# A change to a kernel

A Trainium2 kernel in raw Bass for eight cores. Each change is traced through the code before it is run; then its result is given, and at the end why.

## The inputs

From the reference program:

~~~python
kernel_name = 'mk_conv_seq_d2_conv_nchw512_594d44'
~~~

The reference program's inputs, by name, type and shape, before any split over the cores:

~~~text
x: float32 [8, 512, 32, 32]
L0_conv_w_qkv: float32 [1536, 512]
L0_conv_w_proj: float32 [512, 512]
L0_conv_gamma: float32 [512]
L0_conv_beta: float32 [512]
L1_conv_norm_w: float32 [512]
L1_conv_norm_b: float32 [512]
L1_conv_qkv_w: float32 [1536, 512]
L1_conv_qkv_b: float32 [1536]
L1_conv_proj_w: float32 [512, 512]
L1_conv_proj_b: float32 [512]
~~~

## The kernel

This version passes the check below. Parts that the changes do not touch are left out, as marked.

~~~python
import math
from contextlib import ExitStack
import concourse.bass as bass
import concourse.mybir as mybir
import numpy as np
F32 = mybir.dt.float32
F16 = mybir.dt.float16
ALU = mybir.AluOpType
ACT = mybir.ActivationFunctionType
AX = mybir.AxisListType
CORES = 8
LAYERS = 2
P = 128
HALF = 64
COLS = 512
GROUP = 64
EPS = 1e-5
WEIGHT_SCALE = 16.0
# ... lines 19 to 22 left out
OPEN_MAX_SLOTS = (0, 4)
# ... lines 24 to 27 left out
TURN_SLOTS = (None, (14, 16), (13, 15), (10, 11))
V_SLOTS = ((16, 25), (16, 30), (18, 30))
LAST_V_SLOTS = (0, 5)
HELD = ((0, 1), (1, 1), (2, 0))
HELD_SLOTS = (14, 28)
# ... lines 33 to 42 stand in the diff
X1_BIAS_SLOTS = {11: 0, 13: 1, 15: 2, 17: 3}
SUM_SLOTS = {2: 0, 3: 1, 5: 2, 7: 3}
LAST_SUM_SLOTS = {29: (0,), 30: (1,), 31: (2, 3)}
OPEN_WEIGHT_ACTS = {6: 0, 8: 1, 11: 2, 13: 3}
OPEN_WEIGHT_MAXIMA = {3: 0, 8: 1, 9: 2, 10: 3}
# ... lines 48 to 62 left out
def build_program():
    C, N = 512, 1024
    CT = C // P
    PAIRS = CT
    MT = N // P
    NH = N // COLS
    QT = COLS // P
    PW = 3 * P
    ATT = PAIRS * SLOTS
    UNITS = ATT // MT
    RING = 4
    EXP_SCALE = float(HALF) ** -0.5 / WEIGHT_SCALE ** 2
    UNSCALE = 1.0 / WEIGHT_SCALE ** 2
    SHIFT_BONUS = math.log(HEADROOM) / EXP_SCALE / SHIFT_UNIT
    VW, VL = 136, 72
    assert (MT, NH, 2 * NH * MT) == (8, 2, SLOTS)
# ... lines 79 to 84 left out
    items = []
    for L in range(LAYERS):
        items += [("v", L, 0, 1)]
        for p in range(PAIRS):
            if p < PAIRS - 1:
                items += [("qk", L, p + 1, k) for k in range(4)]
            else:
                items += [("v", L, p, 1)]
            if p:
                items += [("turn", L, p - 1, half) for half in range(NH)]
            if p < PAIRS - 1:
                items += [("v", L, p + 1, half) for half in range(2 if p < PAIRS - 2 else 1)]
        items += [("turn", L, PAIRS - 1, half) for half in range(NH)]
    INDEX = {item: n for n, item in enumerate(items)}
    PROJ_INDEX = {it: n for n, it in enumerate(PROJ_ORDER)}
    ACT_READ = {it: n + 1 for n, it in enumerate(i for i in ACT_READS if i[0] != "turn")}
    DVE_READ = {it: n + 1 for n, it in enumerate(i for i in DVE_READS if i[0] in ("cross", "square"))}
# ... lines 102 to 106 left out
    for L in range(LAYERS):
# ... lines 108 to 169 left out
    SIDE = [side_slots(p) for p in range(PAIRS)]
# ... lines 171 to 181 left out
    OPEN_ACT = [{it: n for n, it in enumerate(acts)} for acts in open_acts]
    open_lows = [(Q0, 0), (K0, 0), (K1, 0)]
    open_rests = [(K0, 1), (Q0, 1), (K1, 1), (Q1, 0), (Q1, 1), "v"]
    OPEN_REST = {it: n for n, it in enumerate(open_rests)}
    ACTS, LOWS, RESTS = len(open_acts[0]), len(open_lows), len(open_rests)
    WEIGHTS = {(*at, t): (name, k) for at, name, slots in WEIGHT_SETS for k, t in enumerate(slots)}
    in_time = [((QKV, 0, p), k) for p in range(2) for k in range(CT)] + [WEIGHTS[at] for at in sorted(WEIGHTS)]
    W_DONE = {it: n + 1 for n, it in enumerate(in_time)}
    LOWS_AT = {(*at, *place): (name, k) for (at, name, _), places in zip(WEIGHT_SETS, LOW_SLOTS)
               for k, place in enumerate(places)}
    assert [LOWS_AT[at] for at in sorted(LOWS_AT)] == in_time[2 * CT:]
    with ExitStack() as ctx:
        def sb(name, shape, dt):
            return ctx.enter_context(nc.sbuf_tensor(name, shape, dt))
        def bank(name):
            return ctx.enter_context(nc.psum_tensor(name, [P, COLS], F32))
        def sem(name):
            return ctx.enter_context(nc.semaphore(name))
        w_hi = sb("w_hi", [P, CT, 4 * C], F16)
        w_lo = sb("w_lo", [P, CT, 4 * C], F16)
# ... lines 202 to 204 left out
        x_hi = sb("x_hi", [P, CT, N], F16)
        x_lo = sb("x_lo", [P, CT, N], F16)
        q_a = sb("q_a", [P, 2, 2, N], F16)
        q_b = sb("q_b", [P, 2, 2, N], F16)
        k_a = sb("k_a", [P, 2, 2, N], F16)
        k_b = sb("k_b", [P, 2, 2, N], F16)
        v = sb("v", [P, 2, MT, 2, VW], F16)
        p_f32 = sb("p_f32", [P, RING, 2 * COLS], F32)
        p_hi = sb("p_hi", [P, 2, MT, COLS], F16)
        p_lo = sb("p_lo", [P, 2, MT, COLS], F16)
# ... lines 215 to 217 left out
        o_hi = sb("o_hi", [P, CT, N], F16)
        o_lo = sb("o_lo", [P, CT, N], F16)
        o_hi_f32, o_lo_f32 = (t[:, :, :].rearrange("p c n -> p (c n)").bitcast(F32) for t in (o_hi, o_lo))
        open_whole = {it: o_hi_f32[:, n * COLS:(n + 1) * COLS] for n, it in enumerate((Q0, Q1, K0, K1))}
# ... lines 222 to 225 left out
        group_mean = sb("group_mean", [P, P], F32)
        params = sb("params", [P, 8 * CT], F32)
        no_bias = sb("no_bias", [P, 1], F32)
        qkv_bias, proj_bias = params[:, 0:3 * CT], params[:, 3 * CT:4 * CT]
        gain = (params[:, 4 * CT:5 * CT], params[:, 6 * CT:7 * CT])
        offset = (params[:, 5 * CT:6 * CT], params[:, 7 * CT:8 * CT])
        maxes = sb("maxes", [P, 2, 2, MT], F32)
        shift_rows = sb("shift_rows", [MT, 3, P], F16)
        recip = sb("recip", [P, 2, QT], F32)
        x_sums = sb("x_sums", [P, 2, CT], F32)
        late = sb("late", [P, NH, 7, CT], F32)
        early = sb("early", [P, 5, CT], F32)
# ... lines 238 to 244 stand in the diff
        norm_b = [sb(f"norm_b{n}", [P, CT], F32) for n in range(2)]
        norm_a_unscaled = sb("norm_a_unscaled", [P, CT], F32)
        res_bias = sb("res_bias", [P, CT], F32)
        minus_half = sb("minus_half", [P, CT], F32)
        s_bank = [bank("s_bank0"), bank("s_bank1")]
        o_bank = [bank("o_bank0"), bank("o_bank1")]
        m_bank = [bank("m_bank0"), bank("m_bank1"), o_bank[1]]
        g_bank = [bank("g_bank0"), bank("g_bank1")]
        open_bank = [{Q0: o_bank[0], Q1: o_bank[1], K0: g_bank[0], K1: g_bank[1], "v": s_bank[1]},
                     {Q0: o_bank[0], Q1: s_bank[1], K0: g_bank[0], K1: g_bank[1], "v": o_bank[1]}]
        x_loaded = [[sem(f"x_loaded{nh}_{k}") for k in range(CT)] for nh in range(NH)]
        w_loaded = [sem(f"w_loaded{k}") for k in range(CT)]
# ... lines 257 to 262 stand in the diff
        open_made, open_act, open_low, open_rest = sem("open_made"), sem("open_act"), sem("open_low"), sem("open_rest")
        g_made, g_high, g_free = sem("g_made"), sem("g_high"), sem("g_free")
        proj_made, act_read, dve_read = sem("proj_made"), sem("act_read"), sem("dve_read")
        q_copied = [sem(f"q_copied{h}") for h in range(2)]
        k_copied = [sem(f"k_copied{h}") for h in range(2)]
        max_made, max_read = sem("max_made"), sem("max_read")
        rows_joined = sem("rows_joined")
        shift_placed = [sem("shift_placed0"), sem("shift_placed1")]
        late_shift_placed = sem("late_shift_placed")
        s_made, p_made, p_rest, p_rest_last = sem("s_made"), sem("p_made"), sem("p_rest"), sem("p_rest_last")
        o_made, o_recip, o_read = sem("o_made"), sem("o_recip"), sem("o_read")
        links = sem("links")
        x1_made, h_made, x1_biased = sem("x1_made"), sem("h_made"), sem("x1_biased")
        h_made_act = sem("h_made_act")
        x_squared, x_summed = sem("x_squared"), sem("x_summed")
        early_ready, early_made, late_ready, late_made = (sem(name) for name in ("early_ready", "early_made", "late_ready",
                                                                                 "late_made"))
        var_ready = [sem(f"var_ready{n}") for n in range(2)]
        rstd_ready = [sem(f"rstd_ready{n}") for n in range(2)]
        norm_ready = sem("norm_ready")
        out_ready, stored = sem("out_ready"), sem("stored")
# ... lines 284 to 288 left out
        def sums_bank(u):
            return o_bank[u == UNITS - 1]
        def half_cols(nh):
            return slice(nh * COLS, (nh + 1) * COLS)
# ... lines 293 to 296 left out
        def proj_bank(L, ot, nh):
            first = INDEX[("turn", L, PAIRS - 1, 1)] % 2
            if nh:
                return (m_bank[0:2] + s_bank)[ot]
# ... lines 301 to 312 left out
        def bias(L, column, rows=slice(0, P)):
            return qkv_bias[rows, column:column + 1] if L else no_bias[rows, :]
# ... lines 315 to 326 left out
        def _(sp):
# ... lines 328 to 331 left out
            def place_shift(L, p, h, part=None):
# ... lines 333 to 335 left out
                if part is not None:
                    t0, t1, slot = part * QT, (part + 1) * QT, 2 * part
                row = q_b[r:r + 1, p % 2, h, t0 * P:t1 * P].rearrange("o (a n) -> o a n", a=t1 - t0)
                done = late_shift_placed if part == 1 else shift_placed[h]
                sp.dma_start(row, shift_rows[0:t1 - t0, slot, :]).then_inc(done, 16)
            def open_layer(L):
                for what, h in ((K1, 0), (K1, 1), (Q1, 0), (Q1, 1)):
                    sp.wait_ge(open_act, L * ACTS + OPEN_ACT[L][("high", what, h)] + 1)
# ... lines 344 to 346 left out
            def load_x(k, nh):
                sp.dma_start(x_f32[:, k, half_cols(nh)], x[k * P:(k + 1) * P, half_cols(nh)]).then_inc(x_loaded[nh][k], 16)
# ... lines 349 to 394 left out
            for n, (ot, nh) in enumerate(PROJ_ORDER):
                sp.wait_ge(out_ready, n + 1)
                sp.dma_start(out[ot * P:(ot + 1) * P, half_cols(nh)], y[:, ot, half_cols(nh)]).then_inc(stored, 16)
            sp.wait_ge(stored, 16 * CT * NH)
        @block.gpsimd
        def _(pool):
            steps = [0]
            def step(ins):
                steps[0] += 1
                ins.then_inc(const_step, 1)
                pool.wait_ge(const_step, steps[0])
            step(pool.memset(no_bias[:, :], 0.0))
            step(pool.memset(ident[:, :], 0.0))
            step(pool.affine_select(out=ident[:, :], in_=ident[:, :], compare_op=ALU.not_equal, fill=1.0, base=0,
                                    pattern=[[-1, P]], channel_multiplier=1))
            step(pool.memset(row_max, 0.0))
            step(pool.memset(group_mean[:, :], 0.0))
# ... lines 412 to 417 stand in the diff
                    r = shift_row(h)
                    step(pool.memset(k_b[own(1 - h), st, h, :], 0.0))
                    step(pool.memset(k_b[r:r + 1, st, h, :], SHIFT_UNIT))
                    step(pool.memset(q_b[own(1 - h), st, h, :], 0.0))
                step(pool.memset(v[:, st, :, :, HALF:HALF + 1], 1.0))
                pool.engine_nop().then_inc(const_ready, 1)
            def low_parts(L):
                for j in range(POOL_RESTS):
                    u, mt = (2 * j) // MT, (2 * j) % MT
                    pool.wait_ge(p_made, L * ATT + 2 * j + 2)
                    pool.tensor_tensor(p_lo[:, u % 2, mt:mt + 2, :],
                                       p_f32[:, j % RING, :].rearrange("p (t n) -> p t n", t=2),
                                       p_hi[:, u % 2, mt:mt + 2, :], ALU.subtract).then_inc(p_rest, 1)
            def open_layer(L):
                for n, it in enumerate(open_rests):
                    what = it if it == "v" else it[0]
                    if n:
                        pool.wait_ge(open_rest, L * RESTS + n)
                    pool.wait_ge(open_act, L * ACTS + max(OPEN_ACT[L][("whole", what)],
                                                          OPEN_ACT[L][("high", "v") if it == "v" else ("high", *it)]) + 1)
                    if it == "v":
                        ins = pool.tensor_tensor(v[:, 0, 0:QT, :, VL:VL + HALF],
                                                 open_whole["v"].rearrange("p (m h d) -> p m h d", m=QT, h=2),
                                                 v[:, 0, 0:QT, :, 0:HALF], ALU.subtract)
                    else:
                        (which, nh), h = open_part(what), it[1]
                        upper, lower, rows = ((q_a, q_b, own(h)), (k_a, k_a, own(1 - h)))[which]
                        ins = pool.tensor_tensor(lower[rows, 0, h, half_cols(nh)], open_whole[what][own(h), :],
                                                 upper[own(h), 0, h, half_cols(nh)], ALU.subtract)
                    ins.then_inc(open_rest, 1)
                pool.wait_ge(open_rest, (L + 1) * RESTS)
            def root(n):
                pool.wait_ge(var_ready[n], 1)
# ... lines 451 to 457 stand in the diff
            open_layer(0)
            low_parts(0)
            for n in range(2):
                root(n)
            for k in range(CT):
                x_rest(k)
# ... lines 464 to 467 left out
        def _(pe):
            def qkv_terms(p, which, k, cols):
                wh, wl = w_hi[:, k, qkv_cols(p, which)], w_lo[:, k, qkv_cols(p, which)]
                return [(wh, x_hi[:, k, cols]), (wh, x_lo[:, k, cols]), (wl, x_hi[:, k, cols])]
# ... lines 472 to 477 left out
            def proj_terms(ot, nh, c0, c1):
                cols, terms = half_cols(nh), []
                for c in range(c0, c1):
                    wh, wl = w_hi[:, c, proj_cols(ot)], w_lo[:, c, proj_cols(ot)]
                    terms += [(wh, o_hi[:, c, cols]), (wh, o_lo[:, c, cols]), (wl, o_hi[:, c, cols])]
                return terms
            def claim(item):
                n = INDEX[item]
                if n >= 2:
                    pe.wait_ge(*free(items[n - 2]))
            def products(item, k0=0, k1=None):
                what, L, a, b = item
                g = bank_of(item)
                areas = [g[:, :]]
                if what == "qk":
                    terms = [t for k in range(CT) for t in qkv_terms(a, b // 2, k, half_cols(b % 2))]
                elif what == "v":
# ... lines 495 to 504 left out
            def maximum(item):
                what, L, p, h, *rest = item
# ... lines 507 to 509 left out
                m = m_bank[MAX_BANK[n]]
                if what == "shift":
# ... lines 512 to 524 left out
            def proj_read(L, ot, nh):
                if L:
                    pe.wait_ge(out_ready, PROJ_INDEX[ot, nh] + 1)
                else:
                    pe.wait_ge(act_read, ACT_READ["y", ot, nh])
            def turn(L, p, half):
# ... lines 531 to 534 left out
                pe.wait_ge(o_read, L * UNITS + 4 * p + 3 + half)
# ... lines 536 to 539 left out
            def scores(L, T):
# ... lines 541 to 561 left out
                pe.matmul(s[:, :], k_b[:, st, h, keys], q_b[:, st, h, half_cols(nh)], start=False, stop=True)\
                    .then_inc(s_made, 1)
            def weighted_sum(L, u, q):
                p, h, buf = u // 4, (u // 2) % 2, u % 2
                st, o, U = p % 2, sums_bank(u), L * UNITS + u
                if q == 0:
                    pe.wait_ge(p_rest, L * POOL_RESTS + (MT // 2) * (u + 1))
                    if u:
                        pe.wait_ge(o_read, U)
# ... lines 571 to 583 left out
            def last_sum(L, mt):
                p, u = PAIRS - 1, UNITS - 1
# ... lines 586 to 592 left out
                for q in range(QT):
# ... lines 594 to 599 left out
                    ins = pe.matmul(o[:, c:c + HALF + 1], lo, v[:, st, mt, h, 0:HALF + 1], start=False, stop=last,
                                    skip_group_check=True)
                if mt == MT - 1:
                    ins.then_inc(o_made, 1)
            def open_products(L, it, k):
                which, nh = open_part(it)
                terms = qkv_terms(0, which, k, half_cols(nh))
                for n, term in enumerate(terms):
# ... lines 608 to 611 left out
            def open_layer(L):
                for k in range(CT):
                    pe.wait_ge(w_low, W_DONE[(QKV, L, 0), k])
                    pe.wait_ge(*x_split(L, k, 0))
                    if k == 0 and L:
                        pe.wait_ge(o_read, L * UNITS)
# ... lines 618 to 623 stand in the diff
                    for k in range(run):
                        last = pe.matmul(open_bank[L]["v"][:, j * P:(j + 1) * P], *terms[j * run + k], start=(k == 0),
                                         stop=(k == run - 1))
                    if j == QT - 1:
                        last.then_inc(open_made, 1)
# ... lines 629 to 642 left out
                else:
                    for j in range(QT):
                        first_values(j)
                    pe.wait_ge(x1_made, len(X1_ORDER))
# ... lines 647 to 663 left out
                rest = range(2 * QT, 2 * MT - OPEN_MAX_SLOTS[1])
                for n in rest:
                    maximum(("max", L, 0, 0, *OPEN_MAXIMA[1][n - 2 * QT]))
                    a = size // 2 + (n - rest.start) * (size // 2) // len(rest)
                    products(("v", L, 0, 1), a, size // 2 + (n + 1 - rest.start) * (size // 2) // len(rest))
            def attend(L):
                for p in range(PAIRS):
                    maxes, side, _ = SIDE[p]
                    for t in range(SLOTS):
# ... lines 673 to 684 left out
                        if p and t in TURN_SLOTS[p]:
                            turn(L, p - 1, TURN_SLOTS[p].index(t))
                        if p == PAIRS - 1 and t == LATE_TURN_SLOT:
                            turn(L, p, 0)
                        for it, k0, k1 in side[t]:
# ... lines 690 to 693 left out
                            if it[0] == "held":
                                if it[1:] == HELD[0] and k0 == 0:
                                    pe.wait_ge(w_low, W_DONE[(PROJ, L), CT - 1])
                                    pe.wait_ge(*free(("turn", L, PAIRS - 2, 1)))
# ... lines 698 to 703 left out
                        if p == PAIRS - 1:
                            for q in LATE_SUM_SLOTS.get(t, ()):
                                weighted_sum(L, UNITS - 2, q)
# ... lines 707 to 709 left out
            def close(L):
# ... lines 711 to 717 left out
                pe.wait_ge(*free(("turn", L, PAIRS - 1, 0)))
                project(L, 2, 0, part, whole)
                project(L, 3, 0, 0, whole)
                turn(L, PAIRS - 1, 1)
# ... lines 722 to 726 left out
                for n, (ot, nh) in enumerate(PROJ_ORDER[2:]):
                    if n == 1:
                        pe.wait_ge(*free(("turn", L, PAIRS - 1, 1)))
                    project(L, ot, nh, part if nh else 0, whole)
            def early_means():
                pe.wait_ge(early_ready, 1)
                pe.wait_ge(o_read, UNITS)
# ... lines 734 to 748 stand in the diff
        @block.scalar
        def _(act):
            def weights_high(name, k):
                target, source = weight_parts(name, k, w_hi)
                act.activation(target, source, ACT.Copy, scale=WEIGHT_SCALE).then_inc(w_high, 1)
# ... lines 754 to 762 left out
            def open_layer(L):
                for n, (what, it, *h) in enumerate(open_acts[L]):
# ... lines 765 to 768 left out
                    if it == "v":
                        target = open_whole["v"] if what == "whole" else v[:, 0, 0:QT, :, 0:HALF]
                        if what == "high":
# ... lines 772 to 774 left out
                        ins = act.activation(target, source, ACT.Copy)
                    else:
                        which, nh = open_part(it)
                        rows = own(h[0]) if h else slice(0, P) if it == Q1 else own(1)
                        target = (q_a, k_a)[which][rows, 0, h[0], half_cols(nh)] if h else open_whole[it][rows, :]
                        ins = act.activation(target, source[rows, :], ACT.Identity, bias=bias(L, which * CT, rows))
                    ins.then_inc(open_act, 1)
                evict(("v", L, 0, 1))
            def evict(item):
                what, L, a, b = item
                act.wait_ge(g_made, INDEX[item] + 1)
                g, cols = bank_of(item), half_cols(b % 2)
                if what == "qk":
                    which, st = b // 2, a % 2
                    for h in range(2):
                        last = act.activation((q_a, k_a)[which][own(h), st, h, cols], g[own(h), :], ACT.Identity,
                                              bias=bias(L, which * CT + a, own(h)))
                    last.then_inc(g_high, 1)
                elif what == "v":
                    act.activation(v[:, a % 2, 4 * b:4 * b + 4, :, 0:HALF],
                                   g[:, :].rearrange("p (m h d) -> p m h d", m=4, h=2), ACT.Copy).then_inc(g_high, 1)
                elif what == "turn":
                    act.activation(o_hi[:, a, cols], g[:, :], ACT.Identity, bias=bias(L, 2 * CT + a)).then_inc(g_high, 1)
            def exps(L, T):
                u, j, G = T // MT, T // 2, L * ATT + T
                U, s = L * UNITS + u, s_bank[T % 2]
# ... lines 801 to 805 left out
                act.activation(p_f32[:, j % RING, half_cols(T % 2)], s[:, :], ACT.Exp, scale=EXP_SCALE)
# ... lines 807 to 823 left out
            def add_bias(k):
                act.activation(x_f32[:, k, :], x_f32[:, k, :], ACT.Identity, bias=res_bias[:, k:k + 1])\
                    .then_inc(x1_biased, 1)
            def copy_y(ot, nh):
                act.wait_ge(proj_made, PROJ_INDEX[ot, nh] + 1)
                act.wait_ge(x_squared, ot + 1)
                if (ot, nh) in CROSS_FIRST:
                    act.wait_ge(dve_read, DVE_READ["cross", ot, nh])
                act.activation(y[:, ot, half_cols(nh)], proj_bank(0, ot, nh)[:, :], ACT.Identity, scale=UNSCALE,
                               bias=no_bias[:, :], accum_out=late[:, nh, 1, ot:ot + 1]).then_inc(act_read, 1)
            def square_y(ot, nh):
                act.wait_ge(act_read, ACT_READ["y", ot, nh])
                act.activation(x_lo[:, ot, half_cols(nh)], y[:, ot, half_cols(nh)], ACT.Square,
                               accum_out=late[:, nh, 2, ot:ot + 1]).then_inc(act_read, 1)
            def close(L):
                evict(("turn", L, PAIRS - 1, 0))
                if L:
                    evict(("turn", L, PAIRS - 1, 1))
                    return
                for what, ot, *nh in ACT_READS:
                    if what == "turn":
                        evict(("turn", L, PAIRS - 1, 1))
                    elif what == "y":
                        copy_y(ot, *nh)
                    else:
                        square_y(ot, *nh)
            def x_round(k, nh):
                act.wait_ge(norm_ready, 1)
# ... lines 852 to 864 stand in the diff
                split_x(k, 0)
            for k in range(CT):
                split_x(k, 1)
            act.wait_ge(const_ready, 1)
            open_layer(0)
            attend(0)
# ... lines 871 to 879 stand in the diff
            close(1)
        @block.vector
        def _(dve):
            def weights_low(name, k):
                high, source = weight_parts(name, k, w_hi)
                target, _ = weight_parts(name, k, w_lo)
                dve.wait_ge(w_high, W_DONE[name, k])
                dve.scalar_tensor_tensor(out=target, in0=source, scalar=WEIGHT_SCALE, in1=high, op0=ALU.mult,
                                         op1=ALU.subtract).then_inc(w_low, 1)
            def qk_low(L, p, which, nh, h, source):
                upper, lower, rows = ((q_a, q_b, own(h)), (k_a, k_a, own(1 - h)))[which]
                c, cols = which * CT + p, half_cols(nh)
                return dve.scalar_tensor_tensor(out=lower[rows, p % 2, h, cols], in0=source[own(h), :],
                                                scalar=bias(L, c, own(h)), in1=upper[own(h), p % 2, h, cols],
                                                op0=ALU.add, op1=ALU.subtract)
            def v_low(p, half, source):
                return dve.tensor_tensor(v[:, p % 2, 4 * half:4 * half + 4, :, VL:VL + HALF],
                                         source[:, :].rearrange("p (m h d) -> p m h d", m=4, h=2),
                                         v[:, p % 2, 4 * half:4 * half + 4, :, 0:HALF], ALU.subtract)
            def evict(item):
                what, L, a, b = item
                g, cols = bank_of(item), half_cols(b % 2)
                dve.wait_ge(g_high, HIGHS[item] + 1)
                if what == "qk":
                    for h in range(2):
                        last = qk_low(L, a, b // 2, b % 2, h, g)
                elif what == "v":
                    last = v_low(a, b, g)
                else:
                    last = dve.scalar_tensor_tensor(out=o_lo[:, a, cols], in0=g[:, :], scalar=bias(L, 2 * CT + a),
                                                    in1=o_hi[:, a, cols], op0=ALU.add, op1=ALU.subtract)
                last.then_inc(g_free, 1)
            def read_maximum(item):
                what, L, p, h, *rest = item
                n = MAX_INDEX[item]
                dve.wait_ge(max_made, n + 1)
                m = m_bank[MAX_BANK[n]]
                if what == "shift":
                    tiles, slot = (MT, h) if p or h else (QT, 2 * rest[0])
                    dve.tensor_scalar(shift_rows[0:tiles, slot, :], m[0:tiles, 0:P], -1.0 / SHIFT_UNIT, SHIFT_BONUS,
                                      ALU.mult, ALU.add).then_inc(max_read, 1)
                else:
                    nt, mh = rest
                    dve.tensor_reduce(maxes[:, h, mh, nt:nt + 1], m[:, :], AX.X, ALU.max).then_inc(max_read, 1)
            def join_rows(item):
                _, L, p, h, part = item
# ... lines 926 to 930 left out
            def divide(L, u):
                h, nh, U, p = (u // 2) % 2, u % 2, L * UNITS + u, u // 4
                dve.wait_ge(o_made, U + 1)
                if u % 4 == 0 and U:
                    dve.wait_ge(g_made, INDEX[("turn", L, p - 1, 1) if p else ("turn", L - 1, PAIRS - 1, 1)] + 1)
                o = sums_bank(u)[:, 0:QT * (HALF + 1)].rearrange("p (q d) -> p q d", d=HALF + 1)
                dve.reciprocal(recip[:, u % 2, :], o[:, :, HALF]).then_inc(o_recip, 1)
                dve.wait_ge(o_recip, U + 1)
                dve.tensor_tensor(o_pair[:, nh * QT:(nh + 1) * QT, own(h)], o[:, :, 0:HALF],
                                  recip[:, u % 2, :].unsqueeze(2).to_broadcast([P, QT, HALF]), ALU.mult)\
                    .then_inc(o_read, 1)
# ... lines 942 to 960 left out
            def attend(L):
                for p in range(PAIRS):
                    maxes_at, _, evictions = SIDE[p]
                    for t in range(SLOTS):
# ... lines 965 to 983 left out
                        if L == 0 and p == X_SUM_PAIR and t in X_SUM_SLOTS:
                            k = X_SUM_SLOTS[t]
                            dve.tensor_reduce(x_sums[:, 0, k:k + 1], x_f32[:, k, :], AX.X, ALU.add).then_inc(x_summed, 1)
# ... lines 987 to 990 left out
            def last_rest(L, T):
                u, j = T // MT, T // 2
                dve.wait_ge(p_made, L * ATT + T + 1)
                dve.tensor_tensor(p_lo[:, u % 2, T % MT, :], p_f32[:, j % RING, half_cols(T % 2)],
                                  p_hi[:, u % 2, T % MT, :], ALU.subtract).then_inc(p_rest_last, 1)
            def square_of_y(ot, nh):
                dve.wait_ge(act_read, ACT_READ["y", ot, nh])
                cols = half_cols(nh)
                dve.scalar_tensor_tensor(out=x_lo[:, ot, cols], in0=y[:, ot, cols], scalar=1.0, in1=y[:, ot, cols], op0=ALU.mult, op1=ALU.mult,
                                         accum_out=late[:, nh, 2, ot:ot + 1])
                dve.engine_nop().then_inc(dve_read, 1)
            def x_times_y(ot, nh):
                cols = half_cols(nh)
# ... lines 1004 to 1006 left out
                else:
                    dve.wait_ge(act_read, ACT_READ["y", ot, nh])
                    source = y[:, ot, cols]
                dve.scalar_tensor_tensor(out=x_hi[:, ot, cols], in0=x_f32[:, ot, cols], scalar=offset[0][:, ot:ot + 1],
                                         in1=source, op0=ALU.add, op1=ALU.mult,
                                         accum_out=late[:, nh, 0, ot:ot + 1])
                dve.engine_nop().then_inc(dve_read, 1)
            def finish(ot, nh):
                dve.wait_ge(proj_made, CT * NH + PROJ_INDEX[ot, nh] + 1)
                dve.wait_ge(x1_biased, ot + 1)
                cols = half_cols(nh)
                dve.scalar_tensor_tensor(out=y[:, ot, cols], in0=proj_bank(1, ot, nh)[:, :], scalar=UNSCALE,
                                         in1=x_f32[:, ot, cols], op0=ALU.mult, op1=ALU.add).then_inc(out_ready, 1)
            def close(L):
                last_rest(L, ATT - 2)
                last_rest(L, ATT - 1)
                evict(("turn", L, PAIRS - 1, 0))
                divide(L, UNITS - 1)
                if L:
                    for n, (ot, nh) in enumerate(PROJ_ORDER):
                        if n == 2:
                            evict(("turn", L, PAIRS - 1, 1))
                        finish(ot, nh)
                    return
                for what, *at in DVE_READS:
                    ot, nh = at[0] if at else 0, at[1:]
                    if what == "turn":
                        evict(("turn", L, PAIRS - 1, 1))
                    elif what == "cross":
                        x_times_y(ot, *nh)
                    elif what == "early":
                        early_variance()
                    elif what == "columns":
                        late_columns(ot)
                    else:
                        square_of_y(ot, *nh)
            chain = [0]
            def link(*steps):
                for ins in steps:
                    ins.then_inc(links, 1)
                chain[0] += len(steps)
                return chain[0]
# ... lines 1049 to 1055 stand in the diff
                both, scaled = small_one(0), small_one(1)
                dve.wait_ge(x_squared, CT)
                dve.wait_ge(x_summed, CT)
                link(dve.tensor_copy(gamma, gain[0][:, :]), dve.tensor_copy(by_gain[:, 2, :], gain[0][:, :]))
                link(dve.scalar_tensor_tensor(out=plain, in0=beta, scalar=float(N), in1=one_x, op0=ALU.mult, op1=ALU.add))
                need(link(dve.tensor_scalar(counts, gain[0][:, :], float(N), None, ALU.mult)))
                for ot in range(CT):
                    factor = UNSCALE if (ot, 1) in CROSS_FIRST else 1.0
                    link(dve.tensor_scalar(by_gain[:, 0, ot:ot + 1], gain[0][:, ot:ot + 1], factor, None, ALU.mult))
                link(dve.tensor_tensor(by_gain[:, 3, :], gamma, gamma, ALU.mult),
                     dve.tensor_tensor(by_gain[:, 4, :], gamma, gamma, ALU.mult),
                     dve.tensor_tensor(early[:, 3, :], gamma, plain, ALU.mult),
                     dve.tensor_tensor(early[:, 4, :], gamma, counts, ALU.mult))
                need(link(dve.tensor_tensor(both, one_x, plain, ALU.add)))
                need(link(dve.tensor_tensor(scaled, both, beta, ALU.mult)))
# ... lines 1071 to 1095 stand in the diff
                if (ot, nh) in FROM_PSUM:
                    source, a = proj_bank(0, ot, nh)[:, :], norm_a_unscaled
                dve.scalar_tensor_tensor(out=x_f32[:, ot, cols], in0=source, scalar=a[:, ot:ot + 1],
                                         in1=x_f32[:, ot, cols], op0=ALU.mult, op1=ALU.add).then_inc(x1_made, 1)
# ... lines 1100 to 1156 stand in the diff
                dve.tensor_scalar(h_f32[:, ot, cols], x_f32[:, ot, cols], norm_a[1][:, ot:ot + 1], norm_b[1][:, ot:ot + 1],
# ... lines 1158 to 1164 stand in the diff
                cols = half_cols(nh)
                dve.wait_ge(x_high, nh * CT + k + 1)
                dve.tensor_tensor(x_lo[:, k, cols], x_f32[:, k, cols], x_hi[:, k, cols], ALU.subtract).then_inc(x_low, 1)
            for k in range(CT):
                weights_low((QKV, 0, 0), k)
                x_rest_half(k, 0)
            for k in range(CT):
                x_rest_half(k, 1)
            dve.wait_ge(const_ready, 1)
            dve.wait_ge(params_loaded, 16)
            dve.tensor_scalar(qkv_bias, qkv_bias, WEIGHT_SCALE, None, ALU.mult).then_inc(params_ready, 1)
            open_layer(0)
            attend(0)
# ... lines 1178 to 1197 stand in the diff
    return nc
def kernel(x, L0_conv_w_qkv, L0_conv_w_proj, L0_conv_gamma, L0_conv_beta, L1_conv_norm_w, L1_conv_norm_b,
           L1_conv_qkv_w, L1_conv_qkv_b, L1_conv_proj_w, L1_conv_proj_b):
    from concourse.bass_utils import run_bass_kernel_spmd
# ... lines 1202 to 1220 left out
~~~

## The check

Each version is built for the chip and then run in the instruction-level simulator with its race detector on. The run must end, and the outputs must be finite and agree with the reference within bounds. A version can fail by a data race, a semaphore race, a deadlock, NaN or inf, wrong values, a read of memory that it has not written, or a refusal by the build. The simulator fills memory that was never written with NaN and refuses most reads of bytes that still belong to an earlier tile.

## Change 1, to the kernel above

~~~diff
--- before.py
+++ after.py
@@ -33,10 +33,16 @@
 LATE_SUM_SLOTS = {26: (0,), 27: (1,), 28: (2, 3)}
 LATE_DIVIDE_SLOT, LATE_TURN_SLOT = 29, 30
 PROJ_ORDER = ((2, 0), (3, 0), (1, 0), (0, 1), (1, 1), (2, 1), (3, 1), (0, 0))
-ACT_READS = (('y', 2, 0), ('square', 2, 0), ('y', 3, 0), ('square', 3, 0), ('turn', 1), ('y', 1, 0), ('square', 1, 0), ('y', 0, 1), ('square', 0, 1), ('y', 1, 1), ('square', 1, 1), ('y', 2, 1), ('square', 2, 1), ('y', 3, 1), ('y', 0, 0), ('square', 0, 0))
-DVE_READS = (('cross', 2, 0), ('cross', 3, 0), ('turn', 1), ('early',), ('cross', 1, 0), ('cross', 1, 1), ('cross', 0, 1), ('cross', 2, 1), ('cross', 3, 1), ('square', 3, 1), ('cross', 0, 0), ('columns', 0))
+ACT_READS = (("y", 2, 0), ("square", 2, 0), ("y", 3, 0), ("square", 3, 0), ("turn", 1), ("y", 1, 0), ("y", 0, 1),
+             ("y", 1, 1), ("y", 2, 1), ("square", 0, 1), ("y", 3, 1), ("square", 2, 1), ("square", 3, 1), ("y", 0, 0), ("square", 0, 0))
+DVE_READS = (("cross", 2, 0), ("cross", 3, 0), ("turn", 1), ("early",), ("cross", 1, 0), ("cross", 1, 1), ("cross", 0, 1),
+             ("square", 1, 0), ("cross", 3, 1), ("cross", 2, 1), ("square", 1, 1), ("columns", 1), ("cross", 0, 0),
+             ("columns", 0))
 CROSS_FIRST = ((1, 1), (3, 1))
 EARLY_SLOT = 28
+H_BY_ACT = (1, 3)
+WARM_OPEN = (18, 14)
+WARM_NEXT = (11, 22)
 X1_ORDER = ((0, 0), (1, 0), (2, 0), (3, 0), (0, 1), (1, 1), (2, 1), (3, 1))
 FROM_PSUM = ((0, 0), (1, 0), (0, 1), (1, 1), (2, 1), (3, 1))
 X1_BIAS_PAIR = 1
@@ -238,7 +244,7 @@
         early_mean = sb("early_mean", [P, 5, CT], F32)
         late_mean = sb("late_mean", [P, 6, CT], F32)
         by_gain = sb("by_gain", [P, 5, CT], F32)
-        small = [sb(f"small{n}", [P, CT], F32) for n in range(9)]
+        small = [sb(f"small{n}", [P, CT], F32) for n in range(7)]
         var = [sb(f"var{n}", [P, CT], F32) for n in range(2)]
         rstd = [sb(f"rstd{n}", [P, CT], F32) for n in range(2)]
         norm_a = [sb(f"norm_a{n}", [P, CT], F32) for n in range(2)]
@@ -257,6 +263,7 @@
         pair_loaded = [sem(f"pair_loaded{p}") for p in range(1, PAIRS)]
         next_loaded = [sem(f"next_loaded{n}") for n in range(2)]
         proj_loaded, params_loaded = sem("proj_loaded"), sem("params_loaded")
+        means_filled, table_loaded = sem("means_filled"), sem("table_loaded")
         const_step, const_ready, params_ready = sem("const_step"), sem("const_ready"), sem("params_ready")
         w_high, w_low, x_high, x_low = sem("w_high"), sem("w_low"), sem("x_high"), sem("x_low")
         x_low_pool = sem("x_low_pool")
@@ -412,6 +419,7 @@
             for g in range(P // GROUP):
                 area = slice(g * GROUP, (g + 1) * GROUP)
                 step(pool.memset(group_mean[area, area], 1.0 / (GROUP * N)))
+            pool.engine_nop().then_inc(means_filled, 1)
             step(pool.memset(minus_half[:, :], -0.5))
             for st in range(2):
                 for h in range(2):
@@ -451,7 +459,7 @@
                 pool.tensor_tensor(rstd[n][:, :], var[n][:, :], minus_half[:, :], ALU.pow).then_inc(rstd_ready[n], 1)
             def x_rest(k):
                 cols = half_cols(1)
-                pool.wait_ge(h_made_act, k + 1)
+                pool.wait_ge(h_made_act, len(H_BY_ACT) + k + 1)
                 pool.wait_ge(x_high, (NH + 1) * CT + k + 1)
                 pool.tensor_tensor(x_lo[:, k, cols], h_f32[:, k, cols], x_hi[:, k, cols], ALU.subtract)\
                     .then_inc(x_low_pool, 1)
@@ -618,6 +626,8 @@
                         pe.wait_ge(*free(("turn", L - 1, PAIRS - 1, 1)))
                     for it in (Q0, K0):
                         open_products(L, it, k)
+                    if L == 0 and k == 0:
+                        keep_busy(m_bank[0], WARM_OPEN[1])
                 terms = [t for j in range(QT) for t in v_terms(0, j)]
                 run = len(terms) // QT
                 def first_values(j):
@@ -734,15 +744,24 @@
                 pe.matmul(o_bank[1][:, 0:5 * CT].rearrange("p (s c) -> p s c", c=CT), group_mean[:, :], early[:, :, :],
                           start=True, stop=True).then_inc(early_made, 1)
             def late_means():
-                pe.wait_ge(late_ready, 1)
                 means = o_bank[1][:, 5 * CT:11 * CT].rearrange("p (s c) -> p s c", c=CT)
-                for nh in range(NH):
-                    ins = pe.matmul(means, group_mean[:, :], late[:, nh, 1:7, :], start=(nh == 0), stop=(nh == NH - 1))
+                for n, nh in enumerate((1, 0)):
+                    pe.wait_ge(late_ready, n + 1)
+                    ins = pe.matmul(means, group_mean[:, :], late[:, nh, 1:7, :], start=(n == 0), stop=(n == 1))
                 ins.then_inc(late_made, 1)
+            def keep_busy(bank, count):
+                halves = group_mean[:, :].bitcast(F16)
+                for _ in range(count):
+                    pe.matmul(bank[:, 0:2 * P], halves[:, 0:P], halves[:, :], start=True, stop=True)
+            pe.wait_ge(means_filled, 1)
+            keep_busy(m_bank[0], WARM_OPEN[0])
             open_layer(0)
             attend(0)
             close(0)
+            pe.wait_ge(o_read, UNITS)
+            keep_busy(o_bank[0], WARM_NEXT[0])
             late_means()
+            keep_busy(o_bank[0], WARM_NEXT[1])
             open_layer(1)
             attend(1)
             close(1)
@@ -852,13 +871,15 @@
                 act.wait_ge(x1_made, X1[k, nh])
                 act.activation(x_hi[:, k, half_cols(nh)], x_f32[:, k, half_cols(nh)], ACT.Identity,
                                scale=norm_a[1][:, k:k + 1], bias=norm_b[1][:, k:k + 1]).then_inc(x_high, 1)
-            def normalise(k):
-                cols = half_cols(1)
+            def normalise(k, nh):
+                cols = half_cols(nh)
                 act.activation(h_f32[:, k, cols], x_f32[:, k, cols], ACT.Identity, scale=norm_a[1][:, k:k + 1],
                                bias=norm_b[1][:, k:k + 1]).then_inc(h_made_act, 1)
             def split_x(k, nh):
                 act.wait_ge(x_loaded[nh][k], 16)
                 act.activation(x_hi[:, k, half_cols(nh)], x_f32[:, k, half_cols(nh)], ACT.Copy).then_inc(x_high, 1)
+            act.wait_ge(const_step, 1)
+            act.activation(norm_a[0][:, 0:1], no_bias[:, :], ACT.Copy).then_inc(table_loaded, 1)
             for k in range(CT):
                 act.wait_ge(w_loaded[k], 16)
                 weights_high((QKV, 0, 0), k)
@@ -871,9 +892,11 @@
             close(0)
             for k in range(CT):
                 x_round(k, 0)
+                if k in H_BY_ACT:
+                    normalise(k, 0)
             for k in range(CT):
                 x_round(k, 1)
-                normalise(k)
+                normalise(k, 1)
             act.wait_ge(params_ready, 1)
             open_layer(1)
             attend(1)
@@ -1049,7 +1072,7 @@
             def need(n):
                 dve.wait_ge(links, n)
             def small_one(n):
-                return small[n][:, :]
+                return small[n][:, :] if n < 7 else early[:, n - 7, :]
             def early_terms():
                 gamma, beta, one_x = by_gain[:, 1, :], offset[0][:, :], x_sums[:, 0, :]
                 plain, counts = early[:, 0, :], early[:, 1, :]
@@ -1071,25 +1094,23 @@
                 dve.tensor_tensor(early[:, 2, :], x_sums[:, 1, :], scaled, ALU.add).then_inc(early_ready, 1)
             def early_variance():
                 em = early_mean
+                sq, product, c0, rest, counts2, x_gain = (small_one(n) for n in (0, 1, 8, 9, 10, 11))
                 dve.wait_ge(early_made, 1)
                 need(link(dve.tensor_copy(em[:, :, :], o_bank[1][:, 0:5 * CT].rearrange("p (s c) -> p s c", c=CT))))
-                need(link(dve.tensor_tensor(small_one(0), em[:, 0, :], em[:, 0, :], ALU.mult)))
-                link(dve.scalar_tensor_tensor(out=small_one(8), in0=em[:, 2, :], scalar=EPS, in1=small_one(0),
-                                              op0=ALU.add, op1=ALU.subtract))
+                need(link(dve.tensor_tensor(sq, em[:, 0, :], em[:, 0, :], ALU.mult),
+                          dve.tensor_tensor(counts2, em[:, 1, :], em[:, 1, :], ALU.mult),
+                          dve.tensor_tensor(product, em[:, 0, :], em[:, 1, :], ALU.mult),
+                          dve.tensor_tensor(rest, offset[0][:, :], em[:, 0, :], ALU.subtract)))
+                link(dve.scalar_tensor_tensor(out=c0, in0=em[:, 2, :], scalar=EPS, in1=sq, op0=ALU.add, op1=ALU.subtract),
+                     dve.tensor_tensor(counts2, em[:, 4, :], counts2, ALU.subtract),
+                     dve.tensor_tensor(x_gain, em[:, 3, :], product, ALU.subtract))
             def late_columns(nh):
                 first = 0 if nh else 1
-                if nh == 0:
-                    dve.wait_ge(act_read, max(ACT_READ[what, ot, 0] for what in ("y", "square") for ot in range(CT)))
-                    dve.wait_ge(dve_read, max(DVE_READ["cross", ot, 0] for ot in range(CT)))
-                else:
-                    dve.wait_ge(act_read, len(ACT_READ))
-                    dve.wait_ge(dve_read, len(DVE_READ))
+                dve.wait_ge(act_read, max(n for it, n in ACT_READ.items() if it[2] == nh))
+                dve.wait_ge(dve_read, max(n for it, n in DVE_READ.items() if it[2] == nh))
                 link(dve.tensor_tensor(late[:, nh, 3:5, :], late[:, nh, 0:2, :], by_gain[:, first:first + 2, :], ALU.mult))
-                ins = dve.tensor_tensor(late[:, nh, 5:7, :], late[:, nh, 1:3, :], by_gain[:, 3:5, :], ALU.mult)
-                if nh:
-                    ins.then_inc(late_ready, 1)
-                else:
-                    link(ins)
+                dve.tensor_tensor(late[:, nh, 5:7, :], late[:, nh, 1:3, :], by_gain[:, 3:5, :], ALU.mult)\
+                    .then_inc(late_ready, 1)
             def residual(ot, nh):
                 cols, a = half_cols(nh), norm_a[0]
                 source = y[:, ot, cols]
@@ -1100,57 +1121,65 @@
             def factors():
                 means = o_bank[1][:, 5 * CT:11 * CT].rearrange("p (s c) -> p s c", c=CT)
                 m1, s1, m_cross, m_gain, m_gain2, m_square = (late_mean[:, n, :] for n in range(6))
-                x_mean, counts, _, x_gain, counts2 = (early_mean[:, n, :] for n in range(5))
-                sq, t1, t3, t4, u, w1, z, inverse, c0 = (small_one(n) for n in range(9))
+                x_mean, counts = early_mean[:, 0, :], early_mean[:, 1, :]
+                sq, p1p1, p1n, p1x, m1x, m1n, m1g, inverse, c0, rest, counts2, x_gain = (small_one(n) for n in range(12))
                 a, b = norm_a[0][:, :], norm_b[0][:, :]
                 dve.wait_ge(late_made, 1)
                 need(link(dve.tensor_copy(late_mean[:, :, :], means)))
                 first = link(dve.tensor_tensor(sq, m1, m1, ALU.mult))
-                second = link(dve.tensor_tensor(t1, m1, counts, ALU.mult), dve.tensor_tensor(t3, m1, x_gain, ALU.mult),
-                              dve.tensor_tensor(t4, m1, counts2, ALU.mult))
+                second = link(dve.tensor_tensor(p1p1, m_gain, m_gain, ALU.mult),
+                              dve.tensor_tensor(p1n, m_gain, counts, ALU.mult),
+                              dve.tensor_tensor(p1x, m_gain, x_mean, ALU.mult))
                 need(first)
                 dve.scalar_tensor_tensor(out=var[0][:, :], in0=s1, scalar=EPS, in1=sq, op0=ALU.add, op1=ALU.subtract)\
                     .then_inc(var_ready[0], 1)
+                third = link(dve.tensor_tensor(m1x, m1, x_gain, ALU.mult), dve.tensor_tensor(m1n, m1, counts, ALU.mult),
+                             dve.tensor_tensor(m1g, m1, gain[0][:, :], ALU.mult))
                 need(second)
-                third = link(dve.tensor_tensor(u, m_gain, t1, ALU.subtract), dve.tensor_tensor(w1, m_cross, t3, ALU.subtract),
-                             dve.scalar_tensor_tensor(out=z, in0=m_gain2, scalar=-2.0, in1=t4, op0=ALU.mult, op1=ALU.add))
+                fourth = link(dve.tensor_tensor(p1p1, m_square, p1p1, ALU.subtract),
+                              dve.tensor_tensor(p1n, p1n, m_gain2, ALU.subtract),
+                              dve.tensor_tensor(sq, sq, counts2, ALU.mult),
+                              dve.tensor_tensor(p1x, m_cross, p1x, ALU.subtract))
+                need(third)
                 dve.wait_ge(var_ready[0], 1)
-                link(dve.reciprocal(inverse, var[0][:, :]))
-                need(third)
-                fourth = link(dve.tensor_tensor(t4, z, m1, ALU.mult), dve.tensor_tensor(t1, u, u, ALU.mult),
-                              dve.tensor_tensor(t3, x_mean, u, ALU.mult))
+                link(dve.tensor_tensor(m1n, m_gain, m1n, ALU.subtract), dve.reciprocal(inverse, var[0][:, :]))
                 need(fourth)
-                fifth = link(dve.tensor_tensor(t4, m_square, t4, ALU.add), dve.tensor_tensor(w1, w1, t3, ALU.subtract))
+                fifth = link(dve.tensor_tensor(p1n, p1n, m1, ALU.mult), dve.tensor_tensor(p1p1, p1p1, sq, ALU.add),
+                             dve.tensor_tensor(p1x, p1x, m1x, ALU.subtract))
                 need(fifth)
-                need(link(dve.tensor_tensor(t4, t4, t1, ALU.subtract)))
-                need(link(dve.tensor_tensor(t4, inverse, t4, ALU.mult)))
-                sixth = link(dve.tensor_tensor(t4, t4, c0, ALU.add))
+                sixth = link(dve.scalar_tensor_tensor(out=p1p1, in0=p1n, scalar=2.0, in1=p1p1, op0=ALU.mult, op1=ALU.add))
+                seventh = link(dve.tensor_tensor(m1g, m1g, m1n, ALU.add))
+                need(sixth)
+                need(link(dve.tensor_tensor(p1p1, inverse, p1p1, ALU.mult)))
+                eighth = link(dve.tensor_tensor(c0, p1p1, c0, ALU.add))
+                need(seventh)
                 dve.wait_ge(rstd_ready[0], 1)
-                need(sixth)
-                seventh = link(dve.tensor_tensor(t1, rstd[0][:, :], w1, ALU.mult))
-                eighth = link(dve.tensor_tensor(a, rstd[0][:, :], gain[0][:, :], ALU.mult),
-                              dve.tensor_tensor(u, rstd[0][:, :], u, ALU.mult),
-                              dve.scalar_tensor_tensor(out=norm_a_unscaled[:, :], in0=rstd[0][:, :], scalar=UNSCALE,
-                                                       in1=gain[0][:, :], op0=ALU.mult, op1=ALU.mult))
-                need(seventh)
-                dve.scalar_tensor_tensor(out=var[1][:, :], in0=t1, scalar=2.0, in1=t4, op0=ALU.mult, op1=ALU.add)\
+                ninth = link(dve.tensor_tensor(p1x, rstd[0][:, :], p1x, ALU.mult))
+                tenth = link(dve.tensor_tensor(m1g, rstd[0][:, :], m1g, ALU.mult))
+                scales = link(dve.scalar_tensor_tensor(out=norm_a_unscaled[:, :], in0=rstd[0][:, :], scalar=UNSCALE,
+                                                       in1=gain[0][:, :], op0=ALU.mult, op1=ALU.mult),
+                              dve.tensor_tensor(a, rstd[0][:, :], gain[0][:, :], ALU.mult))
+                need(max(eighth, ninth))
+                dve.scalar_tensor_tensor(out=var[1][:, :], in0=p1x, scalar=2.0, in1=c0, op0=ALU.mult, op1=ALU.add)\
                     .then_inc(var_ready[1], 1)
-                need(eighth)
-                ninth = link(dve.tensor_tensor(sq, m1, a, ALU.mult), dve.tensor_tensor(u, u, x_mean, ALU.add))
+                need(tenth)
+                need(link(dve.tensor_tensor(rest, rest, m1g, ALU.subtract)))
+                eleventh = link(dve.tensor_tensor(rest, rest, gain[1][:, :], ALU.mult))
+                need(scales)
                 residual(*X1_ORDER[0])
-                need(ninth)
-                tenth = link(dve.tensor_tensor(b, offset[0][:, :], sq, ALU.subtract))
-                need(tenth)
-                eleventh = link(dve.tensor_tensor(u, b, u, ALU.subtract))
-                link(dve.tensor_tensor(res_bias[:, :], b, proj_bias[:, :], ALU.add))
                 need(eleventh)
-                need(link(dve.tensor_tensor(u, u, gain[1][:, :], ALU.mult)))
                 dve.wait_ge(rstd_ready[1], 1)
-                twelfth = link(dve.tensor_tensor(z, rstd[1][:, :], u, ALU.mult))
+                twelfth = link(dve.tensor_tensor(m1n, rstd[1][:, :], rest, ALU.mult))
                 link(dve.tensor_tensor(norm_a[1][:, :], rstd[1][:, :], gain[1][:, :], ALU.mult))
                 need(twelfth)
-                dve.tensor_tensor(norm_b[1][:, :], z, offset[1][:, :], ALU.add).then_inc(norm_ready, 1)
+                dve.tensor_tensor(norm_b[1][:, :], m1n, offset[1][:, :], ALU.add).then_inc(norm_ready, 1)
+                link(dve.tensor_tensor(sq, m1, a, ALU.mult))
                 dve.wait_ge(norm_ready, 1)
+            def bias_of_x1():
+                b, m1_scaled = norm_b[0][:, :], small_one(0)
+                need(chain[0])
+                need(link(dve.tensor_tensor(b, offset[0][:, :], m1_scaled, ALU.subtract)))
+                link(dve.tensor_tensor(res_bias[:, :], b, proj_bias[:, :], ALU.add))
             def normalise(ot):
                 cols = half_cols(0)
                 dve.wait_ge(x1_made, X1[ot, 0])
@@ -1158,7 +1187,10 @@
                                   ALU.mult, ALU.add).then_inc(h_made, 1)
             def x_rest(k):
                 cols = half_cols(0)
-                dve.wait_ge(h_made, k + 1)
+                if k in H_BY_ACT:
+                    dve.wait_ge(h_made_act, H_BY_ACT.index(k) + 1)
+                else:
+                    dve.wait_ge(h_made, k - sum(n < k for n in H_BY_ACT) + 1)
                 dve.wait_ge(x_high, NH * CT + k + 1)
                 dve.tensor_tensor(x_lo[:, k, cols], h_f32[:, k, cols], x_hi[:, k, cols], ALU.subtract).then_inc(x_low, 1)
             def x_rest_half(k, nh):
@@ -1178,20 +1210,14 @@
             close(0)
             late_columns(1)
             factors()
-            normalise(0)
-            residual(*X1_ORDER[1])
-            x_rest(0)
-            normalise(1)
-            residual(*X1_ORDER[2])
-            x_rest(1)
-            normalise(2)
-            residual(*X1_ORDER[3])
-            x_rest(2)
-            normalise(3)
-            residual(*X1_ORDER[4])
-            x_rest(3)
-            for at in X1_ORDER[5:]:
+            for k in range(CT):
+                if k not in H_BY_ACT:
+                    normalise(k)
+                residual(*X1_ORDER[k + 1])
+                x_rest(k)
+            for at in X1_ORDER[CT + 1:]:
                 residual(*at)
+            bias_of_x1()
             open_layer(1)
             attend(1)
             close(1)
~~~

### Trace

1. The diff, hunk by hunk:
   - Tables: new ACT_READS and DVE_READS orders, with `("columns", 1)` and `("columns", 0)` both in DVE_READS; new H_BY_ACT, WARM_OPEN, WARM_NEXT.
   - `small` shrinks from 9 tiles to 7; semaphores `means_filled` and `table_loaded` are new.
   - Pool: an `engine_nop` increments `means_filled`; `x_rest` waits `h_made_act` at `len(H_BY_ACT) + k + 1`.
   - PE: `keep_busy` on m_bank[0] and o_bank[0]; `late_means` takes the halves in order 1, 0, with `late_ready` at 1 and 2.
   - Scalar: an early table-loading activation into norm_a[0]; `normalise(k, nh)` for both halves.
   - Vector: `small_one` above 6 maps to `early`; `early_variance`, `late_columns` and `factors` are rewritten; `bias_of_x1` is new; `x_rest` has two waits; the main sequence becomes a loop.

2. ACT_READ numbers, turn excluded: y20=1, s20=2, y30=3, s30=4, y10=5, y01=6, y11=7, y21=8, s01=9, y31=10, s21=11, s31=12, y00=13, s00=14. DVE_READ: c20=1, c30=2, c10=3, c11=4, c01=5, s10=6, c31=7, c21=8, s11=9, c00=10. Is each square done once? ACT has 20, 30, 01, 21, 31, 00 and DVE has 10, 11, which makes eight.

3. Can the two orders deadlock? `copy_y(1,1)` waits dve_read 4. DVE reaches c11 after c10, which needs act_read 5, already given. c01 needs 6 and s10 needs 5. y31 waits dve_read 7, and c31 comes from PSUM before it. c21 needs act_read 8, given before y31. s11 needs 7, c00 needs 13. PROJ_ORDER supplies (0,1), (1,1), (2,1), (3,1), (0,0) in a compatible order. No cycle in the printed waits.

4. `small_one`: indices 7 to 11 are early rows 0 to 4. Could DVE overwrite `early` while PE reads it? `early_variance` begins with `dve.wait_ge(early_made, 1)`, incremented by the matmul that reads early. That closes the overwrite. c0, rest, counts2 and x_gain (rows 1 to 4) are written there before `factors` reads them, and the first `need` in `factors` counts every earlier link. `inverse`, row 0, is written in `factors` before use.

5. h waits: DVE normalises k=0 and 2, so h_made becomes 1 and 2; `k - sum(...) + 1` gives 1 for k=0 and 2 for k=2. ACT normalises (1,0) and (3,0) first, so h_made_act is 1 and 2, matching `H_BY_ACT.index(k) + 1`. The second half gives 3 to 6, matching 2+k+1 on Pool. These counts agree.

6. Early warm-up: `means_filled` follows the steps that fill group_mean, each of which Pool waits for, so the fp16 view is initialised. It is [P, 256], and `halves[:, 0:P]` is a legal 128-column stationary operand; the output of 256 fp32 columns fits one bank. The ACT read of no_bias waits `const_step` 1, the first memset. Only Pool increments const_step, each step waited for, so the value is unambiguous.

7. Warm-up before late_means writes o_bank[0][:, 0:256] after `o_read` reaches UNITS, so the divisions have read both sum banks. The nh=0 branch of `proj_bank` is left out, so whether o_bank[0] also holds a projection cannot be settled here.

8. `late_means`: `for n, nh in enumerate((1, 0))` with `pe.wait_ge(late_ready, n + 1)`. First trip: late_ready ≥ 1, read `late[:, 1, 1:7, :]`. Second trip: late_ready ≥ 2, read `late[:, 0, 1:7, :]`. Who increments? `late_columns(nh)` does once per call, through its rows 5:7 instruction. Does that instruction cover rows 3:5? The link instruction precedes it on the strict-FIFO vector queue.

9. How often is `late_columns` called? In `close(0)` the loop has `elif what == "columns": late_columns(ot)`, and `ot` is `at[0]`. DVE_READS therefore calls late_columns(1) after s11 and late_columns(0) after c00. The main sequence still has, as unchanged lines, `close(0)`, `late_columns(1)`, `factors()`. So there are three calls: 1, 0, 1. In the earlier table only columns 0 was inside and this outer call supplied columns 1; the outer call now repeats a half already made.

10. What does the third call do? Its waits are act_read ≥ 12 and dve_read ≥ 9, both met long before. It rewrites `late[:, 1, 3:5, :]` from rows 0:2 and `late[:, 1, 5:7, :]` from rows 1:3, then takes late_ready to 3. Inputs and outputs are disjoint rows, so the values are identical to the first call; no wrong sum would follow.

11. Is the rewrite ordered against PE? PE's first matmul reads late[:, 1, 1:7, :] once late_ready is 1, and carries no increment of its own; only the second, through `ins.then_inc(late_made, 1)`, signals. DVE waits `late_made` in `factors`, after the third call. Nothing between the first and third call waits for that PE read. The c00 wait on act_read 13 traces back to PE's projection (0,0), but PE runs all of `close(0)` before `late_means`, so it proves only that earlier PE work finished. The other direction also has no order: PE passes at late_ready 1 or 2, and nothing makes it wait for 3. The architecture page of the Trainium skill says engines run in parallel and synchronise only through semaphores. The DVE write and PE read of `late[:, 1, 3:7, :]` are unordered.

12. Could late_ready itself be a semaphore race? All three increments come from DVE in FIFO order, and the waits at 1 and 2 are met by the first and second; the third is awaited nowhere. No separate fault there.

13. Remaining places: `bias_of_x1` begins with `need(chain[0])`, covering the link that writes m1·a into small 0, then writes norm_b[0] and res_bias. ACT's guard before `add_bias` is in left-out lines, so it stays open. In `factors`, `need(max(eighth, ninth))` covers both inputs of var[1], and `need(scales)` precedes the first residual, so norm_a_unscaled is complete.

14. Weighing: waits and counts agree, and the repeated call writes unchanged values, so neither a hang nor a wrong result is indicated. The repeated write beside PE's read of the same bytes is unordered on every schedule, which a detector working from semaphore ordering should report. The forecast is a data race on `late`.

Verdict before the run: it fails with a data race (chance of passing: 6 in 100).

### Result

The version failed with a data race.

~~~text
RaceCondition: Single-core race (core 0)
WRITE(late) without proper synchronization with prior op READ(late) which is PE instruction #2678, but this WRITE is only synchronized with PE instructions through #2666.
Prior Instruction I-3635 :  PE Matmult out=[dt.float32@o_bank1_set+20:[[512, 128], [1, 24]]] in=[dt.float32@late_set+32:[[56, 128], [1, 24]], dt.float32@group_mean_set:[[128, 128], [1, 128]]] start_tensor_calc=True stop_tensor_calc=False tile_size=(128, 128) tile_position=(0, 0) 
Current Instruction I-8610 : DVE TensorTensor out=[dt.float32@late_set+40:[[56, 128], [1, 8]]] in=[dt.float32@late_set+28:[[56, 128], [1, 8]], dt.float32@by_gain_set:[[20, 128], [1, 8]]] op=AluOpType.mult  update:S[links]++1
~~~

## Trying a fix

Steps 9 to 11 found this fault. The WRITE at `late_set+40` (nh 1, rows 3:5, `S[links]++1`) belongs to the outer `late_columns(1)`; the READ at `late_set+32` is the first matmul of `late_means`. Deleting that leftover call removes the repeated write while keeping the early split.

~~~diff
--- before.py
+++ after.py
@@ -1209,5 +1209,4 @@
             attend(0)
             close(0)
-            late_columns(1)
             factors()
             for k in range(CT):
~~~

Each half is now written once, before its own increment of `late_ready`, which ends at 2 as `late_means` expects. `factors` still waits for `late_made`, and `chain` is computed while building, so the `links` waits shrink with the deleted link. What remains is a fault hidden behind the first: the warm-up writes to `o_bank[0]` and the later write of `res_bias` rest on left-out lines. Both look likely to be ordered through other waits. Chance of passing: 85 in 100.

The patched version passed the check.

The run confirms that the repeated call was the fault under this check; the patched version was not run on a chip. The patch cures it by removing the write, adds no wait, and gives up neither the early half nor any overlap. The forecast's view of `o_bank[0]` and `res_bias` was a guess at left-out lines. The pass settles that only for the simulator, and no run tested those hunks alone.

## Why change 1 failed

The deciding rule is that a write after another engine's read needs semaphore order between them; it is in the message and in the Trainium skill's architecture page. Before the change, the outer `late_columns(1)` held the only increment of `late_ready`, and `late_means` waited for it before both matmuls, so every write of `late` came first.

By the code the third call recomputes the same values from unchanged rows, so a chip would probably read right sums (not run); the page still calls unsynchronised access a hazard.

The trace in hindsight. Steps 9 and 11 decided it, and they hold: the outer call was left in place, and its write stands beside a PE read that it does not wait for. Step 14's "unordered on every schedule" holds too, since the wait on `late_made` comes later.

One part of step 3 is unproven. It says "c31 comes from PSUM before it", which rests on left-out lines of `x_times_y` and was inferred from `CROSS_FIRST`; "c00 needs 13" agrees with the table.

Step 7 left `o_bank[0]` open and step 13 left the `add_bias` guard open. The patched version keeps both pieces of code, so its pass settles them for the simulator only.

To carry over. When a call that prepares data and signals another engine is moved into a table-driven loop, check that the old direct call is gone, because a repeat can rewrite the buffer after the consumer has been released. That is a race unless semaphores order the write and the read, even if the values are equal.
